# A change to a kernel

A Trainium2 kernel in raw Bass. Each change is traced through the code before it is run; then its result is given, and at the end why.

## The inputs

From the reference program:

~~~python
kernel_name = 'mk_vit_tower_d2_tok_img256_r4_cf2a62'
~~~

The reference program's inputs, by name, type and shape:

~~~text
x: float32 [4, 64, 64, 64]
L0_tok_qkv_w: float32 [192, 64]
L0_tok_qkv_b: float32 [192]
L0_tok_proj_w: float32 [64, 64]
L0_tok_proj_b: float32 [64]
L0_attn_W_qkv: float32 [192, 64]
L0_attn_W_proj: float32 [64, 64]
L0_attn_b_proj: float32 [64]
L0_attn_temperature: float32 [1]
L0_ffn_route_id: int32 [64]
L0_ffn_Wi: float32 [128, 64]
L0_ffn_bi: float32 [128]
L0_ffn_Wr: float32 [2, 16, 128, 128]
L0_ffn_br: float32 [2, 16, 128]
L0_ffn_Ws: float32 [2, 1, 128, 128]
L0_ffn_bs: float32 [2, 1, 128]
L0_ffn_Wo: float32 [64, 128]
L0_ffn_bo: float32 [64]
L1_attn_Wqkv: float32 [64, 192]
L1_attn_bqkv: float32 [192]
L1_ffn_weight: float32 [1, 8, 64, 64]
L1_ffn_proj_w: float32 [8, 64]
L1_ffn_proj_b: float32 [8]
L1_ffn_scale: float32 [1, 1, 64]
~~~

## The kernel

This version passes the check below. Parts that the changes do not touch are left out, as marked.

~~~python
from contextlib import ExitStack
import numpy as np
import concourse.bass as bass
from concourse import mybir
F32 = mybir.dt.float32
BF16 = mybir.dt.bfloat16
I32 = mybir.dt.int32
ALU = mybir.AluOpType
ACT = mybir.ActivationFunctionType
AX = mybir.AxisListType
P = 128
B, H, W, C = 4, 64, 64, 64
NH, HD = 8, 8
TOK = B * H * W
TILES = TOK // P
WIN = 8
QP = 4
NQ = QP * QP
HALF = 3
KS = QP + 2 * HALF
NKL = KS * KS
NKT = WIN * WIN
PW = W + 2 * HALF
CMOD = 12
NAUG = KS + CMOD + 1
BIG = 1.0e9
HID, NEXP, NLAY = 128, 16, 2
KL_ROWS = C + NAUG
NG = 8
EPS = 1e-5
ALPHA = 0.99
STRIPS = H // QP
GP = 4
def shape_tables():
# ... lines 35 to 37 left out
    d = ch % HD
    half = HD // 2
    freq = (1.0 / 10000.0 ** (np.arange(0, half, 2, dtype=np.float32) / half)).astype(np.float32)
    f = freq[(d % half) // 2]
    wpos = np.arange(WIN * W)
    pos = np.where((d < half)[:, None], (wpos // WIN % WIN)[None, :], (wpos % WIN)[None, :])
    ang = (pos.astype(np.float32) * f[:, None]).astype(np.float32)
    cos, sin = np.cos(ang), np.sin(ang) * np.where(d % 2 == 0, -1.0, 1.0)[:, None]
    scale = np.float32(HD ** -0.5)
    t["cos"] = np.concatenate([cos, cos * scale]).astype(np.float32)
    t["sin"] = np.concatenate([sin, sin * scale]).astype(np.float32)
    hq = np.arange(P)
    t["headmask"] = (hq[:, None] // NQ == ch[None, :] // HD).astype(np.float32)
    t["sel"] = (hq[:, None] % NQ == np.arange(NQ)[None, :]).astype(np.float32)
    t["onehot"] = np.repeat(np.eye(32, dtype=np.float32)[:, :, None], NKL, 2).reshape(32, -1)
    aug = np.zeros((STRIPS, NAUG, KS, PW), np.float32)
    for r in range(KS):
# ... lines 55 to 60 left out
    aug[STRIPS - 1, KS + CMOD, KS - HALF:, :] = 1
    t["kaug"] = aug.reshape(STRIPS, NAUG, KS * PW)
    qa = np.zeros((NAUG, QP, W), np.float32)
    for r in range(QP):
# ... lines 65 to 72 left out
    qa[KS + CMOD] = -BIG
    qa = qa.reshape(NAUG, QP, W // QP, QP).transpose(0, 2, 1, 3).reshape(NAUG, W // QP, 1, NQ)
    t["qaug"] = np.repeat(qa, NH, 2).reshape(NAUG, -1)
    i = np.arange(P, dtype=np.float64)
    dm = np.where(i[None, :] >= i[:, None], ALPHA ** (i[None, :] - i[:, None]), 0.0) / np.sqrt(C)
    t["decay"] = dm.astype(np.float32)
    t["decay_q"] = np.tile((ALPHA ** (i + 1) / np.sqrt(C))[None, :], (C, 2)).astype(np.float32)
    t["keep"] = np.repeat((np.arange(TOK // 256) % STRIPS != 0).astype(np.float32)[None, :], P, 0)
    t["decay_k"] = (ALPHA ** (P - 1 - i))[:, None].astype(np.float32)
    return t
def build(nc, a, out):
    ctx = ExitStack()
    with ctx:
        def sb(name, shape, dt=F32):
            return ctx.enter_context(nc.sbuf_tensor(name, shape, dt))
        def sem(name):
            return ctx.enter_context(nc.semaphore(name))
        bank = {n: ctx.enter_context(nc.psum_tensor("ps_" + n, [P, 512], F32)) for n in ("T", "J1", "AV", "OT")}
        double = [ctx.enter_context(nc.psum_tensor("ps_D%d" % n, [P, 1024], F32)) for n in range(2)]
        bank["J2"], bank["MX"] = double[0][:, 0:512], double[0][:, 512:1024]
        bank["S0"], bank["S1"] = double[1][:, 0:512], double[1][:, 512:1024]
        h = sb("h", [P, TILES, C])
        ident = sb("ident", [P, P])
        cos, sin = sb("cos", [P, 512]), sb("sin", [P, 512])
        headmask, sel = sb("headmask", [P, C]), sb("sel", [P, NQ])
        onehot_f = h[0:32, 0:32 * NKL // C, :].rearrange("p t c -> p (t c)")
        onehot = sb("onehot", [P, 32 * NKL], BF16)
        decay, decay_q, decay_k = sb("decay", [P, P]), sb("decay_q", [C, 256]), sb("decay_k", [P, 1])
        w_qk, w_qk_swap, w_v1, w_p1 = sb("w_qk", [P, 128]), sb("w_qk_swap", [P, 128]), sb("w_v1", [P, C]), sb("w_p1", [P, C])
        w_q2, w_k2, w_v2, w_p2 = sb("w_q2", [P, C]), sb("w_k2", [P, C]), sb("w_v2", [P, C]), sb("w_p2", [P, C])
        temp = sb("temp", [C, 1])
        w_i = sb("w_i", [P, HID])
        experts = sb("experts", [P, NLAY, NEXP + 1, HID + 1])
        shared = sb("shared", [P, NLAY, HID + 1])
        w_o, b_o, ones_row = sb("w_o", [P, C]), sb("b_o", [P, C]), sb("ones_row", [P, P])
        w_q3, w_k3, w_kv3 = sb("w_q3", [P, C]), sb("w_k3", [P, C]), sb("w_kv3", [P, 128])
        w_gate = sb("w_gate", [P, 3 * NG])
        w_bin, w_rest = sb("w_bin", [P, C * C * NG // P]), sb("w_rest", [P, C * C * NG // P])
        w_3 = sb("w_3", [P, 3, C * C * NG // P], BF16)
        w_parts = sb("w_parts", [P, C * C], BF16)
        pair_sel = sb("pair_sel", [P, 2], BF16)
        pair_f = sb("pair_f", [P, 2])
        scale_bc = sb("scale_bc", [P, C])
        route_i, route_f, route_ok, route_x = sb("route_i", [1, 64], I32), sb("route_f", [1, 64]), sb("route_ok", [1, 64]), sb("route_x", [1, 64], I32)
        minus_half = sb("minus_half", [P, 4])
        zeros = sb("zeros", [C, HALF * PW])
        xin = sb("xin", [P, 4, C])
        xT = sb("xT", [P, 512])
        t_cos, t_sin, rot = sb("t_cos", [P, 512]), sb("t_sin", [P, 512]), sb("rot", [P, 512])
        qexp = sb("qexp", [P, NH * 512])
        q_blocks = qexp[:, :].rearrange("k (p h q) -> k p h q", h=NH, q=NQ)
        kpatch, xpatch = sb("kpatch", [P, 2, 16 * NKL]), sb("xpatch", [P, 2, 16 * NKL])
        kst, xst = sb("kst", [P, KS * PW]), sb("xst", [C, KS * PW])
        vsb = sb("vsb", [P, 2, 16, P])
        m_sb, mT = sb("m_sb", [P, P]), sb("mT", [P, 2, P], BF16)
        prob = sb("prob", [P, 2, 512])
        rec, selr, msk = sb("rec", [P, 2, GP]), sb("selr", [P, 2, GP * NQ]), sb("msk", [P, 2, GP * C])
        aT = sb("aT", [P, 512])
        rstd_warm = sb("table_warm", [P, 1])
        xn = sb("xn", [P, 4, C])
        xpad, kpad, q_sb = sb("xpad", [P, WIN * PW]), sb("kpad", [C, WIN * PW]), sb("q_sb", [C, 512])
        xnT = [sb("xnT%d" % n, [P, 256]) for n in range(3)]
        ln_sb = {}
        for n, t in (("pre", 4), ("ffn", 2), ("ret", 2), ("bin", 2)):
            ln_sb[n] = (sb("stats_" + n, [P, t, 6]), sb("mv_" + n, [P, t, 2]), sb("veps_" + n, [P, t]), sb("rstd_" + n, [P, t]))
        xn_f, xn_r = sb("xn_f", [P, 2, C]), sb("xn_r", [P, 2, C])
        keep = sb("keep", [P, NSTRIP])
        hidT = sb("hidT", [P, 3, 256])
        w_exp = sb("w_exp", [P, NLAY, HID + 1])
        qk3, qd3 = sb("qk3", [P, 512]), sb("qd3", [P, 256])
        kd3, v3, sd3 = sb("kd3", [P, 2, C]), sb("v3", [P, 2, C]), sb("sd3", [P, 2, P])
        state = sb("state", [P, 2, C])
        xn2 = sb("xn2", [P, 2, 2, C])
        xb2 = sb("xb2", [P, 2, 256], BF16)
        g3 = sb("g3", [P, 2, 256], BF16)
        sgn, prod = sb("sgn", [P, 2, 1024], BF16), sb("prod", [P, 2, 1024], BF16)
        ys, yo = sb("ys", [P, 2, C]), sb("yo", [P, 2, C])
        kx_d = nc.dram_tensor("kx_d", (B, 2, C, PW * PW), F32, kind="Internal").ap()
        qs_d = nc.dram_tensor("qs_d", (C, TOK), F32, kind="Internal").ap()
# ... lines 152 to 157 left out
        s_parts = sem("gate_weights_split")
        s_moved = sem("gate_weight_parts_moved")
        def named(prefix, *names):
            return {n: sem(prefix + "_" + n) for n in names}
        def times(count, most=None):
            if isinstance(count, int):
                return max(min(count, most) if most else count, 0) + 1
            return count + 1
        s_settled = sem("settled")
        def settle(eng):
            eng.sem_inc(s_settled, 1)
        core = ("max_scores", "max_done", "maxT", "negmax", "scores", "exp_done", "av_done", "rec_done",
                "norm_done", "sel_done", "attn_out", "v_ps", "v_sb", "q_in", "k_in", "x_patch", "k_patch", "proj", "h_done")
        T1 = named("tok", "x_in", "xT_ps", "xT_sb", "qk_ps", "rope_mul", "rope", *core)
        T2 = named("loc", *core)
        L = named("pre", "stats", "mv", "veps", "rstd", "xn", "xT_ps", "xT_sb", "k_ps", "q_ps", "k_sb", "q_sb", "stored", "padded")
        FF = named("ffn", "stats", "mv", "veps", "rstd", "xn", "xT_ps", "xT_sb", "w_in", "hid_ps", "hid_sb", "out_ps", "h_done")
        RT = named("ret", "stats", "mv", "veps", "rstd", "xn", "xT_ps", "xT_sb", "qk_ps", "qk_sb", "kv_ps", "kd", "v", "qd", "s_ps",
                   "sd", "kv_sum", "state", "reset", "out_ps", "h_done")
        BN = named("bin", "stats", "mv", "veps", "rstd", "xn", "xT_ps", "xb", "xT_sb", "g_ps", "gates", "w_ps", "sign", "prod",
                   "y_part", "y_ps", "y_scaled", "y", "stored")
        def operand(buf, n, at, narrow):
            if narrow:
                return buf[:, at * n:(at + 1) * n].bitcast(BF16).rearrange("p (n e) -> p n e", e=2)[:, :, 1]
            return buf[:, at * n:(at + 1) * n]
        KL = C + NAUG
        q_half = [qexp[:, par * NH * 256:(par + 1) * NH * 256] for par in range(2)]
        def tok_at(p):
            return QP * (p // 2 % 2), WIN * (p // 4) + QP * (p % 2)
        def loc_at(p):
            return 0, QP * p
        TOKC = dict(nv=1, s=T1, nk=NKT, np=32, ng=8, credit=0, kv=P, at=tok_at,
                    q=lambda par, p, narrow: operand(qexp, P, p, narrow),
                    k=lambda par, p, narrow: operand(rot, NKT, p // 4, narrow), v=lambda par, p: vsb[:, par, p // 4, :])
        LOCC = dict(nv=2, s=T2, nk=NKL, np=16, ng=4, credit=4, kv=NKL, at=loc_at,
# ... lines 193 to 195 left out
        S = [bank["S0"], bank["S1"]]
        def inside(i):
            return i if not isinstance(i, int) or 0 <= i < NSTRIP else None
        def staggered(eng, strips):
            for j in range(3):
                strips(j, j % 2)
            with eng.Fori(3, NSTRIP - 1, 2) as j:
                strips(j, 1)
                strips(j + 1, 0)
            for j in range(NSTRIP - 1, NSTRIP + 3):
                strips(j, j % 2)
        def strips_ahead(eng, front, strip):
            front(0, 0)
            strip(0, 0, True)
            with eng.Fori(1, NSTRIP - 1, 2) as i:
                strip(i, 1, True)
                strip(i + 1, 0, True)
            strip(NSTRIP - 1, 1, False)
        NT = TOK // 512
        NS = TOK // 256
        block = ctx.enter_context(nc.Block())
        @block.sync
        def _(sp):
            loads = [(ident[:, :], a["ident"]), (cos[:, :], a["cos"]), (sin[:, :], a["sin"]), (headmask[:, :], a["headmask"]),
# ... lines 220 to 223 left out
                     (shared[:, :, :], a["shared"]), (w_o[:, :], a["w_o"]), (b_o[:, :], a["b_o"]),
                     (w_q3[:, :], a["w_q3"]), (w_k3[:, :], a["w_k3"]), (w_kv3[:, :], a["w_kv3"]), (w_gate[:, :], a["w_gate"]),
                     (w_bin[:, :], a["w_bin"]), (pair_f[:, :], a["pair"]), (scale_bc[:, :], a["scale"].broadcast_to((P, C))),
                     (route_i[:, :], a["route"]), (keep[:, :], a["keep"]), (experts[:, :, 0:NEXP, :], a["experts"])]
            for stage in (T1, T2, L, FF, RT, BN):
# ... lines 229 to 242 left out
            for b in range(B):
                for j in range(2):
                    for at in (0, (PW - HALF) * PW):
                        sp.dma_start(kx_d[b, j, :, at:at + HALF * PW], zeros[:, :]).then_inc(L["padded"], 16)
            with sp.Fori(0, B) as b:
                with sp.Fori(0, WIN) as w:
# ... lines 249 to 254 left out
                    sp.wait_ge(L["q_sb"], times((i + 1) * 2))
                    settle(sp)
                    sp.dma_start(dst[bass.ds(b * 2 + 1, 1), :, bass.ds((w * WIN + HALF) * PW, WIN * PW)].rearrange("a c n -> (a c) n"),
                                 xpad[0:C, :]).then_inc(L["stored"], 16)
                    sp.dma_start(dst[bass.ds(b * 2, 1), :, bass.ds((w * WIN + HALF) * PW, WIN * PW)].rearrange("a c n -> (a c) n"),
                                 kpad[:, :]).then_inc(L["stored"], 16)
                    sp.dma_start(qs_d[:, bass.ds(i * 512, 512)], q_sb[:, :]).then_inc(L["stored"], 16)
            sp.wait_ge(L["stored"], times(48 * NT))
            sp.wait_ge(L["padded"], times(16 * 4 * B))
            sp.wait_ge(T1["scores"], times(NT * TOKC["ng"]))
            for par in range(2):
                sp.dma_start(q_half[par][C:KL, :], a["qaug"]).then_inc(T2["q_in"], 16)
            def strip_in(b, s, par):
                i = b * STRIPS + s
                src = kx_d.rearrange("b j c n -> (b j) c n")
                sp.wait_ge(T2["x_patch"], times(i))
                settle(sp)
                sp.dma_start(xst[:, :], src[bass.ds(b * 2 + 1, 1), :, bass.ds(s * (QP * PW), KS * PW)].rearrange("a c n -> (a c) n")).then_inc(T2["k_in"], 16)
                sp.wait_ge(T2["k_patch"], times(i))
                settle(sp)
                sp.dma_start(kst[0:C, :], src[bass.ds(b * 2, 1), :, bass.ds(s * (QP * PW), KS * PW)].rearrange("a c n -> (a c) n")).then_inc(T2["k_in"], 16)
                sp.dma_start(kst[C:KL, :], a["kaug"][bass.ds(s, 1), :, :].rearrange("a c n -> (a c) n")).then_inc(T2["k_in"], 16)
                sp.wait_ge(T2["scores"], times(i * LOCC["ng"]))
                sp.wait_ge(T2["q_in"], times(i * 16 * NH + 32))
                for n in range(NH):
                    sp.dma_start(q_blocks[n * HD:(n + 1) * HD, 16 * par:16 * par + 16, n, :],
                                 qs_d[n * HD:(n + 1) * HD, bass.ds(i * 256, 256)].rearrange("d (p q) -> d p q", q=NQ)).then_inc(T2["q_in"], 16)
            with sp.Fori(0, B) as b:
                with sp.Fori(0, STRIPS // 2) as pair:
                    strip_in(b, pair * 2, 0)
                    strip_in(b, pair * 2 + 1, 1)
            sp.wait_ge(s_prep, 2)
            sp.wait_ge(s_route, 4)
            sp.wait_ge(s_parts, 5)
            for k in range(3):
                for g in range(NG):
                    r = P // NG
                    sp.dma_start(w_parts[k * NG + g:k * NG + g + 1, :].rearrange("a (r n) -> a r n", r=r), w_3[g * r:(g + 1) * r, k:k + 1, :]).then_inc(s_moved, 16)
            def weights_in(i):
                sp.wait_ge(FF["hid_sb"], times(i * 3))
                settle(sp)
                e = sp.value_load(route_x[0:1, bass.ds(i, 1)], min_val=0, max_val=NEXP)
                sp.dma_start(w_exp[:, :, :], experts[:, :, bass.ds(e, 1), :].rearrange("p l a n -> p l (a n)")).then_inc(FF["w_in"], 16)
            def store(i):
                sp.wait_ge(BN["y"], times(i + 1))
                settle(sp)
                sp.dma_start(o_v[:, bass.ds(i * 2, 2), :], yo[:, :, :]).then_inc(BN["stored"], 16)
            def stores(j):
                if not isinstance(j, int) or j < NS:
                    weights_in(j)
                if not isinstance(j, int) or j >= 4:
                    store(j - 4)
            for j in range(4):
                stores(j)
            with sp.Fori(4, NS) as j:
                stores(j)
            for j in range(NS, NS + 4):
                stores(j)
            sp.wait_ge(BN["stored"], times(16 * NS))
        @block.gpsimd
        def _(gp):
            fills = [(xT[:, :], 0.0), (aT[:, :], 0.0), (xnT[0][:, :], 0.0), (xnT[1][:, :], 0.0), (xnT[2][:, :], 0.0), (xT[C:C + 1, :], 1.0), (aT[C:C + 1, :], 1.0), (xnT[0][C:C + 1, :], 1.0), (xnT[1][C:C + 1, :], 1.0), (xnT[2][C:C + 1, :], 1.0),
                     (ones_row[:, :], 0.0), (ones_row[0:1, :], 1.0), (minus_half[:, :], -0.5), (zeros[:, :], 0.0), (xpad[:, :], 0.0),
                     (kpad[:, :], 0.0), (vsb[:, :, :, :], 0.0), (vsb[:, :, :, C:C + 1], 1.0), (qexp[:, :], 0.0), (onehot[:, :], 0.0),
                     (kpatch[:, :, :], 0.0), (xpatch[:, :, :], 0.0), (prob[:, :, :], 0.0), (qk3[:, :], 0.0), (qd3[:, :], 0.0), (state[:, :, :], 0.0),
                     (g3[:, :, :], 0.0), (w_parts[:, :], 0.0), (m_sb[:, :], 0.0), (experts[:, :, NEXP:NEXP + 1, :], 0.0)]
            assert len(fills) == NCONST
            for n, (dst, value) in enumerate(fills):
                if n:
                    gp.wait_ge(s_const, n)
                gp.memset(dst, value).then_inc(s_const, 1)
            gp.wait_ge(s_const, NCONST)
            def patches(buf, n):
                v = buf[0:n, :]
                return bass.AP(v.tensor, v.offset, [list(v.ap[0]), [QP, 16], [PW, KS], [1, KS]])
            def inv_std(name, q, i, after):
                _, _, veps, rstd = ln_sb[name]
                gp.wait_ge(after[0], times(*after[1:]))
                gp.wait_ge(q["veps"], times(i + 1))
                gp.tensor_tensor(rstd[:, :], veps[:, :], minus_half[:, 0:veps.shape[1]], ALU.pow).then_inc(q["rstd"], 1)
            with gp.Fori(0, NT) as i:
                inv_std("pre", L, i, (L["rstd"], i))
            def strip_patches(i, par):
                gp.wait_ge(T2["k_in"], times((i + 1) * 48))
                gp.wait_ge(T2["k_patch"], times(i))
                gp.wait_ge(T2["v_ps"], times(i * 2))
                settle(gp)
                gp.tensor_copy(xpatch[0:C, par, :].rearrange("c (p r w) -> c p r w", p=16, r=KS), patches(xst, C)).then_inc(T2["x_patch"], 1)
                gp.wait_ge(T2["scores"], times(i * LOCC["ng"]))
                settle(gp)
                gp.wait_ge(T2["x_patch"], times(i + 1))
                settle(gp)
                gp.tensor_copy(kpatch[0:KL, par, :].rearrange("c (p r w) -> c p r w", p=16, r=KS), patches(kst, KL)).then_inc(T2["k_patch"], 1)
# ... lines 348 to 350 left out
            def inv_stds(j):
                if not isinstance(j, int) or j < NS:
                    inv_std("ffn", FF, j, (BN["rstd"], j - 2))
                if not isinstance(j, int) or 1 <= j < NS + 1:
                    inv_std("ret", RT, j - 1, (FF["rstd"], j + 1, NS))
                if not isinstance(j, int) or j >= 2:
                    inv_std("bin", BN, j - 2, (RT["rstd"], j, NS))
# ... lines 358 to 364 left out
        def _(pe):
            def peak(c, i, par, g):
                q, nk, ng = c["s"], c["nk"], c["ng"]
                pe.wait_ge(q["max_done"], times(i * ng + g))
                for u in range(GP):
                    mm = pe.matmul(bank["MX"][:, u * nk:(u + 1) * nk], c["q"](par, g * GP + u, True), c["k"](par, g * GP + u, True),
                                   start=True, stop=True)
                mm.then_inc(q["max_scores"], 1)
            def turn_maxima(c, i):
                q = c["s"]
                pe.wait_ge(q["max_done"], times((i + 1) * c["ng"]))
                pe.wait_ge(q["negmax"], times(i))
                pe.transpose(bank["T"][:, 0:P], m_sb[:, :], ident[:, :]).then_inc(q["maxT"], 1)
            def attention(c, i, par, between=lambda g: None):
                q, nk, ng = c["s"], c["nk"], c["ng"]
                pe.wait_ge(q["negmax"], times(i + 1))
                def scores(g):
                    pe.wait_ge(q["exp_done"], times(i * ng + g + 1))
                    settle(pe)
                    for u in range(GP):
                        o = S[g % 2][0:nk, u * P:(u + 1) * P]
                        pe.matmul(o, c["k"](par, g * GP + u, False), c["q"](par, g * GP + u, False), start=True, stop=False)
                        mm = pe.matmul(o, onehot_v[:, g * GP + u, 0:nk], mT[:, par, :], start=False, stop=True)
                    mm.then_inc(q["scores"], 1)
                def values(g):
                    pe.wait_ge(q["exp_done"], times(i * ng + g + 3))
                    pe.wait_ge(q["norm_done"], times((i * ng + g) * 2))
                    for u in range(GP):
                        mm = pe.matmul(bank["AV"][:, u * P:(u + 1) * P], prob[0:c["kv"], g % 2, u * P:(u + 1) * P],
                                       c["v"](par, g * GP + u), start=True, stop=True)
                    mm.then_inc(q["av_done"], 1)
                def select(g):
                    pe.wait_ge(q["norm_done"], times((i * ng + g + 1) * 2))
                    if g == 0:
                        pe.wait_ge(q["attn_out"], times(i))
                        settle(pe)
                    for u in range(GP):
                        p = g * GP + u
                        r, w = c["at"](p)
                        o = bank["OT"][0:C, :].rearrange("c (r w) -> c r w", w=W)[:, r:r + QP, w:w + QP]
                        mm = pe.matmul(o, msk[:, g % 2, u * C:(u + 1) * C], selr[:, g % 2, u * NQ:(u + 1) * NQ], start=True, stop=True)
                    mm.then_inc(q["sel_done"], 1)
                for g in range(ng + 2):
                    if g < ng:
                        scores(g)
                    between(g)
                    if 1 <= g <= ng:
                        if g == 1:
                            pe.wait_ge(q["v_sb"], times((i + 1) * c["nv"]))
                        values(g - 1)
                    if g >= 2:
                        select(g - 2)
            def project(q, i, n, w):
                pe.wait_ge(q["attn_out"], times(i + 1))
                pe.wait_ge(q["h_done"], times(i))
                for t in range(n):
                    mm = pe.matmul(bank["J2"][:, t * C:(t + 1) * C], aT[:, t * P:(t + 1) * P], w[:, :], start=True, stop=True)
                mm.then_inc(q["proj"], 1)
            def turn(src, width, n, q, k):
                settle(pe)
                for t in range(n):
                    mm = pe.transpose(bank["T"][0:width, t * P:(t + 1) * P], src(t), ident[:, :])
                mm.then_inc(q[k], 1)
# ... lines 428 to 430 left out
            with pe.Fori(0, NT) as i:
# ... lines 432 to 435 left out
                pe.wait_ge(T1["h_done"], times(i))
                pe.matmul(bank["J1"][:, :], w_qk[:, :], xT[:, :], start=True, stop=True)
                pe.matmul(bank["J2"][:, :], w_qk_swap[:, :], xT[:, :], start=True, stop=True).then_inc(T1["qk_ps"], 1)
                pe.wait_ge(T1["attn_out"], times(i))
# ... lines 440 to 450 left out
            with pe.Fori(0, NT) as i:
# ... lines 452 to 457 left out
                settle(pe)
                pe.matmul(bank["J1"][0:C, :], w_k2[:, :], xw, start=True, stop=True).then_inc(L["k_ps"], 1)
                pe.matmul(bank["J2"][0:C, :], w_q2[:, :], xw, start=True, stop=True).then_inc(L["q_ps"], 1)
            pe.sem_inc(T2["scores"], LOCC["credit"])
            pe.sem_inc(T2["v_ps"], 2)
            def local_values(i, par, hf):
                pe.wait_ge(T2["x_patch"], times(i + 1))
                pe.wait_ge(T2["v_sb"], times(i * 2 + hf))
                settle(pe)
                for u in range(8):
                    p = hf * 8 + u
                    mm = pe.matmul(bank["J1"][0:NKL, u * C:(u + 1) * C], xpatch[:, par, p * NKL:(p + 1) * NKL], w_v2[:, :], start=True, stop=True)
                mm.then_inc(T2["v_ps"], 1)
            def front_part(i, par, g):
                if g in (0, 2):
                    local_values(i, par, g // 2)
                if g == 0:
                    pe.wait_ge(T2["k_patch"], times(i + 1))
                    pe.wait_ge(T2["q_in"], times((i + 1) * 16 * NH + 32))
                if g < LOCC["ng"]:
                    peak(LOCC, i, par, g)
                if g == LOCC["ng"]:
                    turn_maxima(LOCC, i)
            def front(i, par):
                for g in range(LOCC["ng"] + 1):
                    front_part(i, par, g)
            def strip(i, par, more):
                def between(g):
                    if more:
                        front_part(i + 1, 1 - par, g)
                    if g == 1 and not (isinstance(i, int) and i == 0):
                        project(T2, i - 1, 2, w_p2)
                attention(LOCC, i, par, between)
            strips_ahead(pe, front, strip)
            project(T2, NS - 1, 2, w_p2)
            pe.wait_ge(s_moved, 16 * 3 * NG + 2)
            def strips(j, par):
                f, r, g, q = (inside(j - k) for k in range(4))
                def weights(q, k, half):
                    pe.wait_ge(BN["sign"], times(q * 8 + k + 1))
                    for u in range(4):
                        mm = pe.matmul(double[k % 2][:, u * 256:(u + 1) * 256],
                                       w_parts[:, (k * 4 + u) * P:(k * 4 + u + 1) * P], g3[:, half, :], start=True, stop=True)
                    mm.then_inc(BN["w_ps"], 1)
                def reduce(k):
                    if k == 0:
                        pe.wait_ge(BN["y_scaled"], times(q))
                    pe.wait_ge(BN["prod"], times(q * 8 + k + 1))
                    for u in range(4):
                        for t in range(2):
                            mm = pe.matmul(bank["AV"][:, t * C + (k * 4 + u) * 2:t * C + (k * 4 + u) * 2 + 2],
                                           prod[:, k % 2, u * 256 + t * P:u * 256 + (t + 1) * P], pair_sel[:, :], start=True, stop=True)
                    mm.then_inc(BN["y_part"], 1)
                for k in range(8):
                    if k < 7 and q is not None:
                        weights(q, k + 1, 1 - par)
                    if k == 7 and g is not None:
                        pe.wait_ge(BN["gates"], times(g + 1))
                        weights(g, 0, par)
                    if k and q is not None:
                        reduce(k - 1)
                    if k == 0 and f is not None:
                        pe.wait_ge(FF["xn"], times((f + 1) * 2))
                        pe.wait_ge(RT["state"], times((f - 1) * 2, 2 * NS))
                        turn(lambda t: xn_f[:, t, :], C, 2, FF, "xT_ps")
                    if k == 1:
                        if f is not None:
                            pe.wait_ge(FF["xT_sb"], times(f + 1))
                            pe.wait_ge(FF["h_done"], times(f))
                            pe.matmul(bank["J1"][:, 0:256], w_i[:, :], xnT[0][:, :], start=True, stop=True).then_inc(FF["hid_ps"], 1)
                        if r is not None:
                            pe.wait_ge(RT["xn"], times((r + 1) * 2))
                            pe.wait_ge(FF["xT_sb"], times(r + 2, NS))
                            turn(lambda t: xn_r[:, t, :], C, 2, RT, "xT_ps")
                    if k == 2:
                        if f is not None:
                            pe.wait_ge(FF["w_in"], times((f + 1) * 16))
                            pe.wait_ge(FF["hid_sb"], times(f * 3 + 1))
                            pe.matmul(bank["J1"][:, 0:256], w_exp[:, 0, 0:HID], hidT[:, 0, :], start=True, stop=True).then_inc(FF["hid_ps"], 1)
                        if g is not None:
                            pe.wait_ge(BN["xn"], times((g + 1) * 2))
                            pe.wait_ge(RT["xT_sb"], times(g + 2, NS))
                            turn(lambda t: xn2[:, t, :, :], P, 2, BN, "xT_ps")
                        if r is not None:
                            pe.wait_ge(RT["xT_sb"], times(r + 1))
                            pe.wait_ge(RT["h_done"], times(r))
                            settle(pe)
                            pe.matmul(bank["OT"][0:C, 0:256], w_q3[:, :], xnT[1][:, :], start=True, stop=True)
                            pe.matmul(bank["OT"][0:C, 256:512], w_k3[:, :], xnT[1][:, :], start=True, stop=True).then_inc(RT["qk_ps"], 1)
                    if k == 3:
                        if g is not None:
                            pe.wait_ge(BN["xT_sb"], times(g + 1))
                            pe.wait_ge(FF["hid_sb"], times(g * 3 + 8, 3 * NS))
                            settle(pe)
                            pe.matmul(bank["J1"][0:3 * NG, 0:256], w_gate[:, :], xnT[2][:, :], start=True, stop=True).then_inc(BN["g_ps"], 1)
                        if r is not None:
                            pe.wait_ge(BN["xb"], times(r))
                            pe.wait_ge(BN["xT_sb"], times(r))
                            for t in range(2):
                                mm = pe.matmul(bank["T"][:, t * P:(t + 1) * P], xnT[1][:, t * P:(t + 1) * P], w_kv3[:, :], start=True, stop=True)
                            mm.then_inc(RT["kv_ps"], 1)
                        if f is not None:
                            pe.wait_ge(FF["hid_sb"], times(f * 3 + 2))
                            pe.wait_ge(BN["gates"], times(f - 1))
                            pe.matmul(bank["J1"][:, 0:256], w_exp[:, 1, 0:HID], hidT[:, 1, :], start=True, stop=True).then_inc(FF["hid_ps"], 1)
                    if k == 4:
                        if r is not None:
                            pe.wait_ge(RT["qk_sb"], times(r + 1))
                            for t in range(2):
                                mm = pe.matmul(bank["OT"][:, t * P:(t + 1) * P], qk3[:, 256 + t * P:256 + (t + 1) * P], qk3[:, t * P:(t + 1) * P],
                                               start=True, stop=True)
                            mm.then_inc(RT["s_ps"], 1)
                        if f is not None:
                            pe.wait_ge(FF["hid_sb"], times(f * 3 + 3))
                            for t in range(2):
                                pe.matmul(bank["J1"][:, t * C:(t + 1) * C], hidT[:, 2, t * P:(t + 1) * P], w_o[:, :], start=True, stop=False)
                                mm = pe.matmul(bank["J1"][:, t * C:(t + 1) * C], ones_row[:, :], b_o[:, :], start=False, stop=True)
                            mm.then_inc(FF["out_ps"], 1)
                    if k == 6 and r is not None:
                        pe.wait_ge(RT["kd"], times(r + 1))
                        pe.wait_ge(RT["v"], times(r + 1))
                        pe.wait_ge(RT["sd"], times(r + 1))
                        pe.wait_ge(RT["qd"], times(r + 1))
                        pe.wait_ge(RT["reset"], times(r + 1))
                        for t in range(2):
                            if t:
                                pe.wait_ge(RT["state"], times(r * 2 + 1))
                                settle(pe)
                            pe.matmul(bank["T"][0:C, 0:C], kd3[:, t, :], v3[:, t, :], start=True, stop=True).then_inc(RT["kv_sum"], 1)
# ... lines 587 to 593 left out
        def _(act):
            def neg_max(c, i, par):
                q = c["s"]
                act.wait_ge(q["maxT"], times(i + 1))
                act.wait_ge(q["scores"], times(i * c["ng"]))
                act.activation(mT[:, par, :], bank["T"][:, 0:P], ACT.Copy, scale=-1.0).then_inc(q["negmax"], 1)
            def attention(c, i, between=lambda g: None):
                q, nk, ng = c["s"], c["nk"], c["ng"]
                for g in range(ng):
                    act.wait_ge(q["scores"], times(i * ng + g + 1 + c["credit"]))
                    act.wait_ge(q["av_done"], times(i * ng + g + 1))
                    act.activation(prob[0:nk, g % 2, :], S[g % 2][0:nk, :], ACT.Exp).then_inc(q["exp_done"], 1)
                    between(g)
                act.wait_ge(q["sel_done"], times((i + 1) * ng + 2))
                act.wait_ge(q["proj"], times(i))
                n = c["np"] * NQ
                act.activation(aT[0:C, 0:n], bank["OT"][0:C, 0:n], ACT.Copy).then_inc(q["attn_out"], 1)
# ... lines 611 to 626 left out
            with act.Fori(0, NT) as i:
# ... lines 628 to 632 left out
                act.activation(kpad[:, :].rearrange("c (r w) -> c r w", w=PW)[:, :, HALF:HALF + W],
                               bank["J1"][0:C, :].rearrange("c (r w) -> c r w", w=W), ACT.Copy).then_inc(L["k_sb"], 1)
            def local_values(i, par, hf):
                act.wait_ge(T2["v_ps"], times(i * 2 + hf + 1 + 2))
                act.wait_ge(T2["av_done"], times((i - 1) * LOCC["ng"] + 2))
                act.activation(vsb[0:NKL, par, hf * 8:hf * 8 + 8, 0:C], bank["J1"][0:NKL, :].rearrange("p (n c) -> p n c", c=C), ACT.Copy).then_inc(T2["v_sb"], 1)
            def front(i, par):
                for hf in range(2):
                    local_values(i, par, hf)
                neg_max(LOCC, i, par)
            def strip(i, par, more):
                def between(g):
                    if more and g in (0, 2):
                        local_values(i + 1, 1 - par, g // 2)
                    if more and g == LOCC["ng"] - 1:
                        neg_max(LOCC, i + 1, 1 - par)
                attention(LOCC, i, between)
            strips_ahead(act, front, strip)
            def strips(j, par):
                f, r, g, q = (inside(j - k) for k in range(4))
                for k in range(8):
                    if q is not None:
                        act.wait_ge(BN["w_ps"], times(q * 8 + k + 1))
                        act.wait_ge(BN["prod"], times(q * 8 + k - 1))
                        act.activation(sgn[:, k % 2, :], double[k % 2][:, :], ACT.Sign).then_inc(BN["sign"], 1)
                    if k == 1:
                        if f is not None:
                            act.wait_ge(FF["xT_ps"], times(f + 1))
                            act.activation(xnT[0][0:C, :], bank["T"][0:C, 0:256], ACT.Copy).then_inc(FF["xT_sb"], 1)
                    if k == 2:
                        if f is not None:
                            act.wait_ge(FF["hid_ps"], times(f * 3 + 1))
                            act.wait_ge(FF["out_ps"], times(f))
                            act.activation(hidT[:, 0, :], bank["J1"][:, 0:256], ACT.Relu).then_inc(FF["hid_sb"], 1)
                        if r is not None:
                            act.wait_ge(RT["xT_ps"], times(r + 1))
                            act.activation(xnT[1][0:C, :], bank["T"][0:C, 0:256], ACT.Copy).then_inc(RT["xT_sb"], 1)
                    if k == 3:
                        if f is not None:
                            act.wait_ge(FF["hid_ps"], times(f * 3 + 2))
                            act.activation(hidT[:, 1, :], bank["J1"][:, 0:256], ACT.Relu, bias=w_exp[:, 0, HID:HID + 1]).then_inc(FF["hid_sb"], 1)
                        if g is not None:
                            act.wait_ge(BN["xT_ps"], times(g + 1))
                            act.wait_ge(BN["prod"], times((g - 1) * 8))
                            act.activation(xnT[2][0:C, :], bank["T"][0:C, 0:256], ACT.Copy).then_inc(BN["xT_sb"], 1)
                            act.activation(xb2[:, par, :], bank["T"][:, 0:256], ACT.Sign).then_inc(BN["xb"], 1)
                        if r is not None:
                            act.wait_ge(RT["qk_ps"], times(r + 1))
                            act.activation(qk3[0:C, :], bank["OT"][0:C, :], ACT.Copy).then_inc(RT["qk_sb"], 1)
                    if k == 4:
                        if f is not None:
                            act.wait_ge(FF["hid_ps"], times(f * 3 + 3))
                            act.activation(hidT[:, 2, :], bank["J1"][:, 0:256], ACT.Relu, bias=w_exp[:, 1, HID:HID + 1]).then_inc(FF["hid_sb"], 1)
                        if r is not None:
                            act.wait_ge(RT["kv_ps"], times(r + 1))
                            act.wait_ge(RT["kd"], times(r + 1))
                            act.activation(v3[:, :, :], bank["T"][:, 0:256].rearrange("p (t n) -> p t n", t=2)[:, :, C:2 * C], ACT.Copy).then_inc(RT["v"], 1)
            staggered(act, strips)
        @block.vector
        def _(dve):
            def maxima(c, i, g):
                q, nk, ng = c["s"], c["nk"], c["ng"]
                dve.wait_ge(q["maxT"], times(i))
                dve.wait_ge(q["max_scores"], times(i * ng + g + 1))
                dve.tensor_reduce(m_sb[:, g * GP:(g + 1) * GP], bank["MX"][:, 0:GP * nk].rearrange("p (u n) -> p u n", u=GP),
                                  AX.X, ALU.max).then_inc(q["max_done"], 1)
# ... lines 699 to 710 left out
            def moments(name, q, i, src):
                stats, mv, veps, _ = ln_sb[name]
                n = stats.shape[1]
                for t in range(n):
                    dve.bn_stats(stats[:, t, :], src(t)).then_inc(q["stats"], 1)
                for t in range(n):
                    dve.wait_ge(q["stats"], times(i * n + t + 1))
                    settle(dve)
                    dve.bn_aggr(mv[:, t, :], stats[:, t, :]).then_inc(q["mv"], 1)
                dve.wait_ge(q["mv"], times((i + 1) * n))
                dve.tensor_scalar(veps[:, :], mv[:, :, 1], EPS, None, ALU.add).then_inc(q["veps"], 1)
            def normalize(name, q, i, src, dst):
                _, mv, _, rstd = ln_sb[name]
                dve.wait_ge(q["rstd"], times(i + 1))
                dve.wait_ge(q["xT_ps"], times(i))
                for t in range(mv.shape[1]):
                    s = src(t)
                    d = dst(t)
                    if len(d.shape) == 3:
                        s = s.rearrange("p (a c) -> p a c", a=1).broadcast_to((P, 2, C))
                    dve.tensor_scalar(d, s, mv[:, t, 0:1], rstd[:, t:t + 1], ALU.subtract, ALU.mult).then_inc(q["xn"], 1)
            def rows(t0, n):
                return h[:, bass.ds(t0, n), :]
            def row(t0):
                return lambda t: h[:, bass.ds(t0 + t, 1), :].rearrange("p a c -> p (a c)")
# ... lines 736 to 755 left out
            dve.tensor_scalar(route_x[:, :], route_f[:, :], float(NEXP), None, ALU.add).then_inc(s_route, 1)
            dve.tensor_copy(w_3[:, 0, :], w_bin[:, :]).then_inc(s_parts, 1)
            dve.wait_ge(s_parts, 3)
            dve.tensor_tensor(w_rest[:, :], w_bin[:, :], w_3[:, 0, :], ALU.subtract).then_inc(s_moved, 1)
            dve.wait_ge(s_moved, 1)
            dve.tensor_copy(w_3[:, 1, :], w_rest[:, :]).then_inc(s_parts, 1)
            dve.wait_ge(s_parts, 4)
            dve.tensor_tensor(w_3[:, 2, :], w_rest[:, :], w_3[:, 1, :], ALU.subtract).then_inc(s_parts, 1)
            dve.tensor_copy(pair_sel[:, :], pair_f[:, :]).then_inc(s_moved, 1)
            with dve.Fori(0, NT) as i:
                dve.wait_ge(T1["qk_ps"], times(i + 1))
                dve.wait_ge(T1["q_in"], times(i * 16 * NH))
                dve.tensor_tensor(t_cos[:, :], bank["J1"][:, :], cos[:, :], ALU.mult).then_inc(T1["rope_mul"], 1)
                dve.tensor_tensor(t_sin[:, :], bank["J2"][:, :], sin[:, :], ALU.mult).then_inc(T1["rope_mul"], 1)
                dve.wait_ge(T1["rope_mul"], times((i + 1) * 2))
                dve.wait_ge(T1["scores"], times(i * TOKC["ng"]))
                dve.tensor_tensor(rot[0:C, :], t_cos[0:C, :], t_sin[0:C, :], ALU.add).then_inc(T1["rope"], 1)
                for pc in range(2):
                    def half(b):
                        return b[C:2 * C, :].rearrange("k (n r p c) -> k p n r c", n=16, r=QP, p=2)[:, pc, :, :, :]
                    dve.tensor_tensor(rot[C:2 * C, :].rearrange("k (n p r c) -> k p n r c", n=16, r=QP, p=2)[:, pc, :, :, :],
                                      half(t_cos), half(t_sin), ALU.add).then_inc(T1["rope"], 1)
                for g in range(TOKC["ng"]):
                    maxima(TOKC, i, g)
# ... lines 780 to 793 left out
            def front(i, par):
                for g in range(LOCC["ng"]):
                    maxima(LOCC, i, g)
            def residual(i):
                dve.wait_ge(T2["proj"], times(i + 1))
                dve.tensor_tensor(rows(i * 2, 2), bank["J2"][:, 0:128].rearrange("p (t c) -> p t c", t=2), rows(i * 2, 2), ALU.add).then_inc(T2["h_done"], 1)
            def strip(i, par, more):
                for g in range(LOCC["ng"] + 1):
                    if g < LOCC["ng"] and more:
                        maxima(LOCC, i + 1, g)
                    if g == 1 and not (isinstance(i, int) and i == 0):
                        residual(i - 1)
                    if g:
                        weigh(LOCC, i, g - 1)
# ... lines 808 to 810 left out
            def add_rows(i, ps, q):
                dve.tensor_tensor(rows(i * 2, 2), bank[ps][:, 0:128].rearrange("p (t c) -> p t c", t=2), rows(i * 2, 2), ALU.add).then_inc(q["h_done"], 1)
            def strips(j, par):
                f, r, g, q = (inside(j - k) for k in range(4))
                if f is not None:
                    moments("ffn", FF, f, row(f * 2))
                for k in range(8):
                    if q is not None:
                        dve.wait_ge(BN["sign"], times(q * 8 + k + 3))
                        dve.wait_ge(BN["y_part"], times(q * 8 + k - 1))
                        dve.tensor_tensor(prod[:, k % 2, :].rearrange("p (u n) -> p u n", u=4), sgn[:, k % 2, :].rearrange("p (u n) -> p u n", u=4),
                                          xb2[:, 1 - par:2 - par, :].broadcast_to((P, 4, 256)), ALU.mult).then_inc(BN["prod"], 1)
                    if k == 0:
                        if f is not None:
                            normalize("ffn", FF, f, row(f * 2), lambda t: xn_f[:, t, :])
                        if r is not None:
                            dve.wait_ge(FF["h_done"], times(r + 1))
                            settle(dve)
                            moments("ret", RT, r, row(r * 2))
                    if k == 1:
                        if r is not None:
                            normalize("ret", RT, r, row(r * 2), lambda t: xn_r[:, t, :])
                            dve.wait_ge(RT["state"], times(r * 2))
                            dve.tensor_scalar(state[0:C, 0, :], state[0:C, 0, :], keep[0:C, bass.ds(r, 1)], None, ALU.mult).then_inc(RT["reset"], 1)
                        if g is not None:
                            dve.wait_ge(RT["h_done"], times(g + 1))
                            settle(dve)
                            moments("bin", BN, g, row(g * 2))
                    if k == 2 and g is not None:
                        normalize("bin", BN, g, row(g * 2), lambda t: xn2[:, t, :, :])
                    if k == 3:
                        if g is not None:
                            dve.wait_ge(BN["g_ps"], times(g + 1))
                            dve.wait_ge(BN["w_ps"], times((g - 1) * 8))
                            dve.tensor_scalar(g3[0:3 * NG, par, :], bank["J1"][0:3 * NG, 0:256], 0.0, None, ALU.is_gt).then_inc(BN["gates"], 1)
                    if k == 4:
                        if r is not None:
                            dve.wait_ge(RT["kv_ps"], times(r + 1))
                            dve.wait_ge(RT["out_ps"], times(r))
                            dve.tensor_scalar(kd3[:, :, :], bank["T"][:, 0:256].rearrange("p (t n) -> p t n", t=2)[:, :, 0:C],
                                              decay_k[:, :], None, ALU.mult).then_inc(RT["kd"], 1)
                            dve.wait_ge(RT["qk_sb"], times(r + 1))
                            dve.tensor_tensor(qd3[0:C, :], qk3[0:C, 0:256], decay_q[:, :], ALU.mult).then_inc(RT["qd"], 1)
                    if k == 5:
                        if r is not None:
                            dve.wait_ge(RT["s_ps"], times(r + 1))
                            dve.tensor_tensor(sd3[:, :, :], bank["OT"][:, 0:256].rearrange("p (t n) -> p t n", t=2),
                                              decay[:, :].rearrange("p (a n) -> p a n", a=1).broadcast_to((P, 2, P)), ALU.mult).then_inc(RT["sd"], 1)
                        if f is not None:
                            dve.wait_ge(FF["out_ps"], times(f + 1))
                            add_rows(f, "J1", FF)
                    if k == 6 and r is not None:
                        for t in range(2):
                            dve.wait_ge(RT["kv_sum"], times(r * 2 + t + 1))
                            dve.wait_ge(RT["reset"], times(r + 1))
                            if t == 1:
                                dve.wait_ge(RT["state"], times(r * 2 + 1))
                                dve.wait_ge(RT["out_ps"], times(r + 1))
                            dve.scalar_tensor_tensor(out=state[0:C, 1 - t, :], in0=state[0:C, t, :], scalar=float(ALPHA ** P),
                                                     in1=bank["T"][0:C, 0:C], op0=ALU.mult, op1=ALU.add).then_inc(RT["state"], 1)
                        add_rows(r, "OT", RT)
                if q is not None:
                    dve.wait_ge(BN["y_part"], times((q + 1) * 8))
                    dve.wait_ge(BN["y"], times(q))
                    dve.tensor_tensor(ys[:, :, :], bank["AV"][:, 0:128].rearrange("p (t c) -> p t c", t=2),
                                      scale_bc[:, :].rearrange("p (a n) -> p a n", a=1).broadcast_to((P, 2, C)), ALU.mult).then_inc(BN["y_scaled"], 1)
                    dve.wait_ge(BN["y_scaled"], times(q + 1))
                    dve.wait_ge(BN["stored"], times(q * 16))
                    dve.tensor_tensor(yo[:, :, :], ys[:, :, :], rows(q * 2, 2), ALU.add).then_inc(BN["y"], 1)
            staggered(dve, strips)
NLOADS = 32
NSTRIP = TOK // 256
NCONST = 30
def _with_bias(w, b):
    return np.concatenate([w, b[None, :]], 0)
def kernel(x, L0_tok_qkv_w, L0_tok_qkv_b, L0_tok_proj_w, L0_tok_proj_b, L0_attn_W_qkv, L0_attn_W_proj, L0_attn_b_proj,
           L0_attn_temperature, L0_ffn_route_id, L0_ffn_Wi, L0_ffn_bi, L0_ffn_Wr, L0_ffn_br, L0_ffn_Ws, L0_ffn_bs, L0_ffn_Wo,
           L0_ffn_bo, L1_attn_Wqkv, L1_attn_bqkv, L1_ffn_weight, L1_ffn_proj_w, L1_ffn_proj_b, L1_ffn_scale):
    import concourse.bacc as _bacc
    from concourse.bass_utils import run_bass_kernel_spmd as _run
    n = np.asarray
    arr = {k: v for k, v in shape_tables().items()}
    arr["pair"] = (np.arange(P)[:, None] // C == np.arange(2)[None, :]).astype(np.float32)
    arr["x"] = n(x)
    w, b = n(L0_tok_qkv_w), n(L0_tok_qkv_b)
    order = np.concatenate([np.arange(C) + C, np.arange(C)])
    arr["w_qk"] = _with_bias(w[order].T, b[order])
    arr["w_qk_swap"] = _with_bias(w[order ^ 1].T, b[order ^ 1])
    arr["w_v1"] = _with_bias(w[2 * C:].T, b[2 * C:])
    arr["w_p1"] = _with_bias(n(L0_tok_proj_w).T, n(L0_tok_proj_b))
    w = n(L0_attn_W_qkv)
    arr["w_q2"], arr["w_k2"], arr["w_v2"] = w[:C].T, w[C:2 * C].T, w[2 * C:].T
    arr["w_p2"] = _with_bias(n(L0_attn_W_proj).T, n(L0_attn_b_proj))
    arr["temp"] = n(L0_attn_temperature).reshape(1, 1)
    arr["w_i"] = _with_bias(n(L0_ffn_Wi).T, n(L0_ffn_bi))
    wr, br, ws, bs = n(L0_ffn_Wr), n(L0_ffn_br), n(L0_ffn_Ws), n(L0_ffn_bs)
    arr["experts"] = np.concatenate([wr.transpose(3, 0, 1, 2), br.transpose(2, 0, 1)[..., None]], 3)
    arr["shared"] = np.concatenate([ws[:, 0].transpose(2, 0, 1), bs[:, 0].T[..., None]], 2)
    arr["w_o"], arr["b_o"] = n(L0_ffn_Wo).T, n(L0_ffn_bo).reshape(1, C)
    arr["route"] = n(L0_ffn_route_id).reshape(1, -1)
    w, b = n(L1_attn_Wqkv), n(L1_attn_bqkv)
    arr["w_q3"], arr["w_k3"] = _with_bias(w[:, :C], b[:C]), _with_bias(w[:, C:2 * C], b[C:2 * C])
    arr["w_kv3"] = _with_bias(w[:, C:], b[C:])
    g = _with_bias(n(L1_ffn_proj_w).T, n(L1_ffn_proj_b))
    arr["w_gate"] = np.concatenate([g, g, g], 1)
    arr["w_bin"] = n(L1_ffn_weight)[0].reshape(NG, C, C // 2, 2).transpose(0, 2, 3, 1).reshape(P, -1)
    arr["scale"] = n(L1_ffn_scale).reshape(1, C)
    nc = _bacc.Bacc("TRN2", target_bir_lowering=False, num_devices=1)
    arrays, aps = {}, {}
    for k in ("w_qk", "w_qk_swap", "w_v1", "w_p1", "w_q2", "w_k2", "w_v2", "w_p2", "w_i", "b_o", "w_q3", "w_k3", "w_kv3", "w_gate"):
        arr[k] = np.pad(arr[k], ((0, P - arr[k].shape[0]), (0, 0)))
    for k, v in arr.items():
        v = np.ascontiguousarray(v)
        arrays["in_" + k] = v
        aps[k] = nc.dram_tensor("in_" + k, v.shape, mybir.dt.from_np(v.dtype), kind="ExternalInput").ap()
    o = nc.dram_tensor("out_0", (B, H * W, C), F32, kind="ExternalOutput").ap()
    build(nc, aps, o)
    return _run(nc, [arrays], core_ids=[0]).results[0]["out_0"]
~~~

## The check

Each version is built for the chip and then run in the instruction-level simulator with its race detector on. The run must end, and the outputs must be finite and agree with the reference within bounds. A version can fail by a data race, a semaphore race, a deadlock, NaN or inf, wrong values, a read of memory that it has not written, or a refusal by the build. The simulator fills memory that was never written with NaN and refuses most reads of bytes that still belong to an earlier tile. The race detector takes semaphore waits and drains, with what follows from them, as order. Queue order serves between TensorE's matmuls and transposes, except in the row-tile case below; on another engine it does not order a compute instruction's write after an earlier compute instruction's read, whatever the distance. It also counts as data races, when nothing orders them, two engines on one PSUM bank and 32-partition quadrant, reads included; two matmuls from different row tiles of one tiling mode into one bank and quadrant; and two Pool instructions in which different Q7 cores both read or both write the same 16 partitions, the cores being counted from each operand's start partition. A wait on an engine's compute instruction covers its earlier compute instructions. Most reads of SBUF or PSUM bytes last written under another tensor's name are refused, padding included.

## Change 1, to the kernel above

~~~diff
--- before.py
+++ after.py
@@ -106,10 +106,10 @@
         shared = sb("shared", [P, NLAY, HID + 1])
         w_o, b_o, ones_row = sb("w_o", [P, C]), sb("b_o", [P, C]), sb("ones_row", [P, P])
         w_q3, w_k3, w_kv3 = sb("w_q3", [P, C]), sb("w_k3", [P, C]), sb("w_kv3", [P, 128])
-        w_gate = sb("w_gate", [P, 3 * NG])
+        w_gate = sb("w_gate", [P, P])
         w_bin, w_rest = sb("w_bin", [P, C * C * NG // P]), sb("w_rest", [P, C * C * NG // P])
         w_3 = sb("w_3", [P, 3, C * C * NG // P], BF16)
-        w_parts = sb("w_parts", [P, C * C], BF16)
+        w_parts = sb("w_parts", [P, C * C // 4], BF16)
         pair_sel = sb("pair_sel", [P, 2], BF16)
         pair_f = sb("pair_f", [P, 2])
         scale_bc = sb("scale_bc", [P, C])
@@ -286,10 +286,12 @@
             sp.wait_ge(s_prep, 2)
             sp.wait_ge(s_route, 4)
             sp.wait_ge(s_parts, 5)
-            for k in range(3):
-                for g in range(NG):
-                    r = P // NG
-                    sp.dma_start(w_parts[k * NG + g:k * NG + g + 1, :].rearrange("a (r n) -> a r n", r=r), w_3[g * r:(g + 1) * r, k:k + 1, :]).then_inc(s_moved, 16)
+            for u in range(4):
+                for k in range(3):
+                    for g in range(NG):
+                        r = g * (P // NG) + u * 4
+                        at = 32 * u + k * NG + g
+                        sp.dma_start(w_parts[at:at + 1, :].rearrange("a (r n) -> a r n", r=4), w_3[r:r + 4, k:k + 1, :]).then_inc(s_moved, 16)
             def weights_in(i):
                 sp.wait_ge(FF["hid_sb"], times(i * 3))
                 settle(sp)
@@ -490,14 +492,15 @@
                 attention(LOCC, i, par, between)
             strips_ahead(pe, front, strip)
             project(T2, NS - 1, 2, w_p2)
-            pe.wait_ge(s_moved, 16 * 3 * NG + 2)
+            pe.wait_ge(s_moved, 16 * 3 * NG * 4 + 2)
             def strips(j, par):
                 f, r, g, q = (inside(j - k) for k in range(4))
                 def weights(q, k, half):
                     pe.wait_ge(BN["sign"], times(q * 8 + k + 1))
-                    for u in range(4):
+                    for u in (0, 2, 1, 3):
+                        r = slice(32 * u, 32 * (u + 1))
                         mm = pe.matmul(double[k % 2][:, u * 256:(u + 1) * 256],
-                                       w_parts[:, (k * 4 + u) * P:(k * 4 + u + 1) * P], g3[:, half, :], start=True, stop=True)
+                                       w_parts[r, k * P:(k + 1) * P], g3[r, half, :], start=True, stop=True)
                     mm.then_inc(BN["w_ps"], 1)
                 def reduce(k):
                     if k == 0:
@@ -549,7 +552,7 @@
                             pe.wait_ge(BN["xT_sb"], times(g + 1))
                             pe.wait_ge(FF["hid_sb"], times(g * 3 + 8, 3 * NS))
                             settle(pe)
-                            pe.matmul(bank["J1"][0:3 * NG, 0:256], w_gate[:, :], xnT[2][:, :], start=True, stop=True).then_inc(BN["g_ps"], 1)
+                            pe.matmul(bank["J1"][:, 0:256], w_gate[:, :], xnT[2][:, :], start=True, stop=True).then_inc(BN["g_ps"], 1)
                         if r is not None:
                             pe.wait_ge(BN["xb"], times(r))
                             pe.wait_ge(BN["xT_sb"], times(r))
@@ -842,7 +845,7 @@
                         if g is not None:
                             dve.wait_ge(BN["g_ps"], times(g + 1))
                             dve.wait_ge(BN["w_ps"], times((g - 1) * 8))
-                            dve.tensor_scalar(g3[0:3 * NG, par, :], bank["J1"][0:3 * NG, 0:256], 0.0, None, ALU.is_gt).then_inc(BN["gates"], 1)
+                            dve.tensor_scalar(g3[:, par, :], bank["J1"][:, 0:256], 0.0, None, ALU.is_gt).then_inc(BN["gates"], 1)
                     if k == 4:
                         if r is not None:
                             dve.wait_ge(RT["kv_ps"], times(r + 1))
@@ -912,8 +915,8 @@
     arr["w_q3"], arr["w_k3"] = _with_bias(w[:, :C], b[:C]), _with_bias(w[:, C:2 * C], b[C:2 * C])
     arr["w_kv3"] = _with_bias(w[:, C:], b[C:])
     g = _with_bias(n(L1_ffn_proj_w).T, n(L1_ffn_proj_b))
-    arr["w_gate"] = np.concatenate([g, g, g], 1)
-    arr["w_bin"] = n(L1_ffn_weight)[0].reshape(NG, C, C // 2, 2).transpose(0, 2, 3, 1).reshape(P, -1)
+    arr["w_gate"] = np.concatenate([g, g, g, np.zeros_like(g)] * 4, 1)
+    arr["w_bin"] = n(L1_ffn_weight)[0].reshape(NG, C, C // 8, 4, 2).transpose(0, 3, 2, 4, 1).reshape(P, -1)
     arr["scale"] = n(L1_ffn_scale).reshape(1, C)
     nc = _bacc.Bacc("TRN2", target_bir_lowering=False, num_devices=1)
     arrays, aps = {}, {}
~~~

### Trace

1. The hunks in order.
 - (a) `w_gate` goes from `[P, 24]` to `[P, P]` fp32, and `w_parts` from `[P, 4096]` to `[P, 1024]` bf16.
 - (b) On the sync queue, 24 DMAs into `w_parts` become 96. Each takes four partitions of `w_3` into row `32*u + k*8 + g`, counted on `s_moved`.
 - (c) On TensorE the `s_moved` wait goes to `16*3*8*4 + 2`. `weights` contracts over partitions `32u..32u+31` in the order 0, 2, 1, 3, into `double[k % 2]`.
 - (d) The gate matmul writes 128 partitions of J1 instead of 24.
 - (e) The VectorE comparison covers 128 partitions of J1 and `g3`.
 - (f) On the host, `w_gate` is tiled four times with a zero block, and `w_bin` is reordered.

2. Hunk (a), space. `w_gate` grows by 104*4 = 416 bytes per partition and `w_parts` shrinks by 3072*2 = 6144 bytes. The total falls, so space closes at once.

3. Host shapes for (f). `g` is 65 x 8, and `[g, g, g, np.zeros_like(g)] * 4` gives 65 x 128. The pad loop brings that to 128 x 128, which matches the new tensor. Column `32u + 8k + g` holds gate g for k = 0..2, and columns `32u + 24..31` are zero.

4. Does the reordered `w_bin` meet the DMA? The axes after the transpose are (g, u, k, t, c), of sizes 8, 4, 8, 2, 64. One g has 4096 values, or 16 rows of 256; one u has 8*2*64 = 1024 values, or 4 rows. The first row of (g, u) is therefore `g*16 + 4u`, which is `r = g * (P // NG) + u * 4`. For g=7, u=3 it is 124, and `w_3[124:128, ...]` stays in bounds. The four rows land as 1024 values in one row, and slice `k*P:(k+1)*P` is the pair formerly numbered `k*4+u`. The output columns in `reduce` use `(k * 4 + u) * 2`, so the numbering agrees.

5. Who writes the bytes that the new operands read? `fills` sets `w_parts[:, :]` and `g3[:, :, :]` to zero over all partitions, and the DMAs fill rows `32u + 0..23`. Rows 24..31 of each block stay zero in `w_parts`. In `g3` they become `0 > 0`, which is 0. No unwritten byte is met.

6. Semaphore count for (b) and (c). There are 4*3*8 = 96 DMAs at 16 each, so 1536, plus the VectorE increments after `w_rest` and after `pair_sel`, so 1538. The wait is `16 * 3 * NG * 4 + 2` = 1538, the full sum, so no partial set can meet it. The earlier `dve.wait_ge(s_moved, 1)` precedes the DMAs, because sync first waits for `s_parts` 5, whose last increment follows that wait. The count closes.

7. Hunks (d) and (e): does the wider J1 access meet another engine in quadrants 1 to 3? For j = 5, f = 5 and g = 3. The gate matmul waits on `FF["hid_sb"]` at `times(g*3 + 8)`, that is f*3+2 = 17 completions, so ScalarE has read the second hidden result. VectorE reads J1 after `BN["g_ps"]`. The third FF matmul waits on `BN["gates"]` at `times(f - 1)`, 4 completions, which includes g = 3. In the tail, j = NSTRIP with f absent, the gate matmul waits on `BN["xT_sb"]`. That follows VectorE's `BN["xn"]`, which comes later in VectorE's stream than `add_rows(f, "J1", FF)`; a wait on an engine's compute instruction covers its earlier compute instructions. The wider access stays ordered.

8. Does the wider `g3` write meet its readers? VectorE waits `BN["w_ps"]` at `times((g - 1) * 8)`, so all eight `weights` of strip g-2 are done. That strip used the same `par` half. TensorE waits on `BN["gates"]` before `weights(g, 0, par)`. The buffer is safe at its new height.

9. Operands of the new matmuls. Stationary `w_parts[32u:32u+32, k*128:...]` is 32 x 128, and moving `g3[32u:32u+32, half, :]` is 32 x 256, both bf16 and both starting at partition 32u. The output is 128 x 256 fp32, which is 1 KiB inside a bank. Start partitions 0, 32, 64 and 96 are the allowed row positions in the Trainium skill's TensorE page. The operands are legal, and each u now occupies its own row tile, (32u, 0).

10. Which banks do the four outputs hit? `double[n]` is `[P, 1024]` fp32, 4 KiB per partition, so two banks: columns 0..511 and 512..1023. For u = 0 the columns are 0..255, first bank; u = 1 takes 256..511, first bank; u = 2 takes 512..767 and u = 3 takes 768..1023, second bank. All four quadrants are written each time, since M = 128.

11. Issue order is u = 0 (row tile 0, bank 1), u = 2 (row tile 64, bank 2), u = 1 (row tile 32, bank 1), u = 3 (row tile 96, bank 2). Does the alternation separate the two writes to one bank? Between u = 0 and u = 1 there is only the u = 2 matmul. There is no `wait_ge`, and the sole increment, `mm.then_inc(BN["w_ps"], 1)`, follows u = 3. The skill's tiling section shows matmuls of different row tiles running at once, their starts about 4 ns apart while each streams for its whole N; here N is 256. So u = 1 can start while u = 0 is still writing bank 1.

12. Does queue order close this? The skill's PSUM page says that different row tiles may not access one bank at the same time and that software must synchronize them. It records error 1004 for such pairs at four or more fp32 columns per matmul, and this is 256. The check likewise withdraws queue order across row tiles. Disjoint columns do not help, because the conflict goes by bank and quadrant. The pair u = 0, u = 1 stays unordered, and so does u = 2, u = 3, from the first `weights(g, 0, par)` at j = 2, k = 7.

13. Remaining place: across calls. `weights(q, k+1, ...)` uses the other double buffer and waits on `BN["sign"]`, which follows `w_ps` of the earlier user of that buffer. That ordering holds, so the fault is confined to one call of four matmuls.

14. Weighing. The data layout, counts and wide gate accesses all hold, so values would agree if the matmuls ran serially. What is met first is the pair of matmuls from row tiles 0 and 32 into the same bank and quadrants with no wait between them. It recurs in every `weights` call on every schedule. A reported data race, of the PSUM bank kind, is expected.

Verdict before the run: it fails with a data race (chance of passing: 8 in 100).

### Result

The version failed with a data race.

~~~text
PsumBankConflict: PSUM bank conflict (core 0): PE WRITE(ps_D0) and the earlier PE WRITE(ps_D0) both use PSUM bank 4, partitions 0-31, and nothing orders them: the earlier instruction is PE instruction #12315 and engine PE is only synchronized with PE instructions through #12309. PSUM collision: two Tensor Engine matmuls from different row tiles (stationary operands at SBUF partitions 0 and 32, tiling mode 32x128) write the same PSUM bank quadrant (partitions 0-127 and 0-127) without ordering. The PE array runs different row tiles of one tiling mode concurrently; on trn2 this is NRT error 1004 (PSUM_COLLISION) at 4 or more fp32 columns per matmul and silently wrong sums at 1-2 columns.
Prior Instruction I-2075 :  PE Matmult wait:S[bin_sign]>=2 out=[dt.float32@ps_D0_set:[[1024, 128], [1, 256]]] in=[dt.bfloat16@g3_set:[[512, 32], [1, 256]], dt.bfloat16@w_parts_set:[[1024, 32], [1, 128]]] start_tensor_calc=True stop_tensor_calc=True tile_size=(32, 128) tile_position=(0, 0) 
Current Instruction I-2077 :  PE Matmult out=[dt.float32@ps_D0_set+256:[[1024, 128], [1, 256]]] in=[dt.bfloat16@g3_set+16384:[[512, 32], [1, 256]], dt.bfloat16@w_parts_set+32768:[[1024, 32], [1, 128]]] start_tensor_calc=True stop_tensor_calc=True tile_size=(32, 128) tile_position=(32, 0) 
~~~

## Trying a fix

Steps 11 and 12 found this fault. I-2075 is u = 0 (partition 0, `ps_D0` columns 0..255), I-2077 is u = 1 (partition 32, from column 256), both in bank 4, and nothing orders them. The repair needs a TensorE wait after the u = 0, 2 pair, which also covers u = 3.

~~~diff
--- before.py
+++ after.py
@@ -158,4 +158,5 @@
         s_parts = sem("gate_weights_split")
         s_moved = sem("gate_weight_parts_moved")
+        s_pair = sem("gate_row_tile_pair")
         def named(prefix, *names):
             return {n: sem(prefix + "_" + n) for n in names}
@@ -499,7 +500,11 @@
                     pe.wait_ge(BN["sign"], times(q * 8 + k + 1))
                     for u in (0, 2, 1, 3):
+                        if u == 1:
+                            pe.wait_ge(s_pair, q * 8 + k + 1)
                         r = slice(32 * u, 32 * (u + 1))
                         mm = pe.matmul(double[k % 2][:, u * 256:(u + 1) * 256],
                                        w_parts[r, k * P:(k + 1) * P], g3[r, half, :], start=True, stop=True)
+                        if u == 2:
+                            mm.then_inc(s_pair, 1)
                     mm.then_inc(BN["w_ps"], 1)
                 def reduce(k):
~~~

The u = 2 completion covers u = 0, so the wait before u = 1 orders both pairs that share a bank, while u = 0 with u = 2 and u = 1 with u = 3, each in different banks, may still overlap. Calls run in the order q*8 + k, so the new count is exact, without the extra one of `times`. Each later increment follows the wait in the queue. The remaining risks are a fault in the wide gate accesses or the data layout that the first message hid; the trace found none. Chance of passing: 88 in 100.

The patched version passed the check.

The run confirms that a TensorE wait on `s_pair` orders both pairs that share a bank, and that no second fault was hidden; the patched version was not run on a chip. It cures the fault and keeps the four row tiles. Given up is overlap of u = 0, 2 with u = 1, 3, of which u = 0 with u = 3 and u = 2 with u = 1 lie in different banks. Counting on `BN["w_ps"]`, its waits adjusted, should also serve, but was not run.

## Why change 1 failed

The deciding rule, in the Trainium skill's PSUM page, is that different row tiles of one tiling mode need software ordering on a bank and quadrant. In the passing kernel `w_parts[:, ...]` and `g3[:, half, :]` used all 128 rows, one row tile, so queue order served.

A chip would be harmed: at 256 columns the skill page gives error 1004.

The trace in hindsight. The forecast was right. Step 12 decided it, resting on steps 9 to 11. The first call it names, j = 2 and k = 7, agrees with the message's `bin_sign>=2`, which is `times(1)`.

Step 13 depends on initial `BN["sign"]` increments in left-out lines. A credit of two fits the `times(q * 8 + k + 3)` of `prod`, but is not printed.

The first run confirms the u = 0, u = 1 pair. It did not report the u = 2, u = 3 pair, since it stopped earlier; the patched version orders both pairs with one wait, so no run tested that pair alone. Its pass also bears out what steps 2 to 8 found of the layout, the counts and the wide gate accesses.

To carry over. When a TensorE contraction is split into row tiles, list each matmul's row tile beside its output bank and quadrants. Two row tiles of one mode on one bank and quadrant need more than queue order between them, such as a wait; another matmul issued in between and disjoint columns do not order them.
